# A change to a kernel

A Trainium2 kernel in Tile. Each change is traced through the code before it is run; then its result is given, and at the end why.

## The reference

~~~python
import numpy as np
import jax
import jax.numpy as jnp
def _softmax(x, axis=-1):
    return jax.nn.softmax(x, axis=axis)
def _gelu(x):
    return jax.nn.gelu(x, approximate=True)
def _silu(x):
    return jax.nn.silu(x)
def _sigmoid(x):
    return jax.nn.sigmoid(x)
def _layernorm(x, axis=-1, eps=1e-5):
    m = jnp.mean(x, axis=axis, keepdims=True)
    v = jnp.var(x, axis=axis, keepdims=True)
    return (x - m) / jnp.sqrt(v + eps)
def _scatter_add(tgt, idx, src, axis=0):
    return tgt.at[idx].add(src)
def _segment_sum(src, seg, n):
    return jax.ops.segment_sum(src, seg, n)
kernel_name = 'mk_conv_preact_d2_conv_nchw256_f5fdcb'
def setup_inputs(seed: int = 0):
    np.random.seed(seed)
    _w = jnp.asarray
    def _rec_inputs():
        import jax
        import jax.numpy as jnp
        _gk = jax.random.key(seed)
        x = -0.0002023 + 1 * jax.random.normal(jax.random.fold_in(_gk, 1), (8, 256, 56, 56), jnp.float32)
        return x
    x = _rec_inputs()
    def _L0_conv_setup():
        import jax, jax.numpy as jnp
        import numpy as np
        K = 7
        PAD = 3
        G = 16
        key = jax.random.key(seed)
        ks = jax.random.split(key, 5)
        B, C, H, W = (8, 256, 56, 56)
        Cr = C // 4
        return {'x': jax.random.normal(ks[0], (B, C, H, W), dtype=jnp.float32), 'w_reduce': jax.random.normal(ks[1], (Cr, C), dtype=jnp.float32) * 0.05, 'b_reduce': jax.random.normal(ks[2], (Cr,), dtype=jnp.float32) * 0.05, 'w_span': jax.random.normal(ks[3], (K * K * G, Cr), dtype=jnp.float32) * 0.05, 'b_span': jax.random.normal(ks[4], (K * K * G,), dtype=jnp.float32) * 0.05}
    _L0_conv_all = _L0_conv_setup()
    _L0_conv_in = {k: v for k, v in _L0_conv_all.items() if k in ('w_reduce', 'b_reduce', 'w_span', 'b_span', )}
    del _L0_conv_all
    def _L1_conv_setup():
        import jax, jax.numpy as jnp
        import numpy as np
        from jax import lax
        BN_EPS = 1e-05
        def ternary_quantize(x):
            mx, mn = (jnp.max(x), jnp.min(x))
            lo = mn + (mx - mn) / 3
            hi = mx - (mx - mn) / 3
            return jnp.where(x < lo, -1.0, jnp.where(x > hi, 1.0, 0.0)).astype(x.dtype)
        def noised_tri_conv(x, w):
            tw = w - jnp.mean(w)
            tq = ternary_quantize(tw)
            out = lax.conv_general_dilated(x, tq, window_strides=(1, 1), padding=((1, 1), (1, 1)), dimension_numbers=('NCHW', 'OIHW', 'NCHW'))
            center = tq[:, :, 1, 1]
            extra = lax.stop_gradient(jnp.einsum('bchw,oc->bohw', x, center))
            return out + extra
        def batch_norm_train(x, gamma, beta):
            mean = jnp.mean(x, axis=(0, 2, 3), keepdims=True)
            var = jnp.var(x, axis=(0, 2, 3), keepdims=True)
            xhat = (x - mean) * lax.rsqrt(var + BN_EPS)
            return xhat * gamma[None, :, None, None] + beta[None, :, None, None]
        key = jax.random.key(seed)
        k = jax.random.split(key, 7)
        C = 256
        x = jax.random.normal(k[0], (16, C, 56, 56), dtype=jnp.float32)
        w1 = jax.random.normal(k[1], (C, C, 3, 3), dtype=jnp.float32) * 0.05
        w2 = jax.random.normal(k[2], (C, C, 3, 3), dtype=jnp.float32) * 0.05
        g1 = jax.random.uniform(k[3], (C,), dtype=jnp.float32, minval=0.5, maxval=1.5)
        b1 = jax.random.normal(k[4], (C,), dtype=jnp.float32) * 0.1
        g2 = jax.random.uniform(k[5], (C,), dtype=jnp.float32, minval=0.5, maxval=1.5)
        b2 = jax.random.normal(k[6], (C,), dtype=jnp.float32) * 0.1
        return {'x': x, 'w1': w1, 'w2': w2, 'g1': g1, 'b1': b1, 'g2': g2, 'b2': b2}
    _L1_conv_all = _L1_conv_setup()
    _L1_conv_in = {k: v for k, v in _L1_conv_all.items() if k in ('w1', 'w2', 'g1', 'b1', 'g2', 'b2', )}
    del _L1_conv_all
    return {
        "x": x,
        "L0_conv_w_reduce": _L0_conv_in["w_reduce"],
        "L0_conv_b_reduce": _L0_conv_in["b_reduce"],
        "L0_conv_w_span": _L0_conv_in["w_span"],
        "L0_conv_b_span": _L0_conv_in["b_span"],
        "L1_conv_w1": _L1_conv_in["w1"],
        "L1_conv_w2": _L1_conv_in["w2"],
        "L1_conv_g1": _L1_conv_in["g1"],
        "L1_conv_b1": _L1_conv_in["b1"],
        "L1_conv_g2": _L1_conv_in["g2"],
        "L1_conv_b2": _L1_conv_in["b2"],
    }
def reference(x, L0_conv_w_reduce, L0_conv_b_reduce, L0_conv_w_span, L0_conv_b_span, L1_conv_w1, L1_conv_w2, L1_conv_g1, L1_conv_b1, L1_conv_g2, L1_conv_b2):
    import jax
    import jax.numpy as jnp
    def _L0_conv_ref(x, w_reduce, b_reduce, w_span, b_span):
        import jax, jax.numpy as jnp
        import numpy as np
        K = 7
        PAD = 3
        G = 16
        B, C, H, W = x.shape
        ker = jnp.einsum('bchw,oc->bohw', x, w_reduce) + b_reduce[None, :, None, None]
        ker = jnp.einsum('bchw,oc->bohw', ker, w_span) + b_span[None, :, None, None]
        ker = ker.reshape(B, G, 1, K * K, H, W)
        xp = jnp.pad(x, ((0, 0), (0, 0), (PAD, PAD), (PAD, PAD)))
        patches = jnp.stack([xp[:, :, i:i + H, j:j + W] for i in range(K) for j in range(K)], axis=2)
        patches = patches.reshape(B, G, C // G, K * K, H, W)
        out = (ker * patches).sum(axis=3)
        return out.reshape(B, C, H, W)
    def _L1_conv_ref(x, w1, w2, g1, b1, g2, b2):
        import jax, jax.numpy as jnp
        import numpy as np
        from jax import lax
        BN_EPS = 1e-05
        def ternary_quantize(x):
            mx, mn = (jnp.max(x), jnp.min(x))
            lo = mn + (mx - mn) / 3
            hi = mx - (mx - mn) / 3
            return jnp.where(x < lo, -1.0, jnp.where(x > hi, 1.0, 0.0)).astype(x.dtype)
        def noised_tri_conv(x, w):
            tw = w - jnp.mean(w)
            tq = ternary_quantize(tw)
            out = lax.conv_general_dilated(x, tq, window_strides=(1, 1), padding=((1, 1), (1, 1)), dimension_numbers=('NCHW', 'OIHW', 'NCHW'))
            center = tq[:, :, 1, 1]
            extra = lax.stop_gradient(jnp.einsum('bchw,oc->bohw', x, center))
            return out + extra
        def batch_norm_train(x, gamma, beta):
            mean = jnp.mean(x, axis=(0, 2, 3), keepdims=True)
            var = jnp.var(x, axis=(0, 2, 3), keepdims=True)
            xhat = (x - mean) * lax.rsqrt(var + BN_EPS)
            return xhat * gamma[None, :, None, None] + beta[None, :, None, None]
        out1 = noised_tri_conv(x, w1)
        out1 = batch_norm_train(out1, g1, b1)
        out1 = jax.nn.relu(out1)
        out2 = noised_tri_conv(out1, w2)
        out2 = batch_norm_train(out2, g2, b2)
        return jax.nn.relu(out1 + out2)
    def _gn(v, G=32, eps=1e-5):
        B_, C_, H_, W_ = v.shape
        g = v.reshape(B_, G, C_ // G, H_, W_)
        m = jnp.mean(g, axis=(2, 3, 4), keepdims=True)
        s = jnp.var(g, axis=(2, 3, 4), keepdims=True)
        return ((g - m) / jnp.sqrt(s + eps)).reshape(v.shape)
    def _ln_c(v, eps=1e-6):
        m = jnp.mean(v, axis=1, keepdims=True)
        s = jnp.var(v, axis=1, keepdims=True)
        return (v - m) / jnp.sqrt(s + eps)
    def _ln_t(v, eps=1e-5):
        m = jnp.mean(v, axis=-1, keepdims=True)
        s = jnp.var(v, axis=-1, keepdims=True)
        return (v - m) / jnp.sqrt(s + eps)
    def _to_tokens(v):
        B_, C_, H_, W_ = v.shape
        return v.reshape(B_, C_, H_ * W_).transpose(0, 2, 1)
    def _from_tokens(t, like):
        B_, C_, H_, W_ = like.shape
        return t.transpose(0, 2, 1).reshape(B_, C_, H_, W_)
    x = x + _L0_conv_ref(_gn(x), L0_conv_w_reduce, L0_conv_b_reduce, L0_conv_w_span, L0_conv_b_span)
    x = x + _L1_conv_ref(_gn(x), L1_conv_w1, L1_conv_w2, L1_conv_g1, L1_conv_b1, L1_conv_g2, L1_conv_b2)
    return x
~~~

## The kernel

This version passes the check below. Parts that the changes do not touch are left out, as marked.

~~~python
from contextlib import ExitStack
import concourse.bass as bass
import concourse.tile as tile
from concourse import mybir, bass_isa
from concourse._compat import with_exitstack
F32 = mybir.dt.float32
F32R = mybir.dt.float32r
AF = mybir.ActivationFunctionType
ALU = mybir.AluOpType
AX = mybir.AxisListType
PSUM = bass.MemoryType.PSUM
DRAM = bass.MemoryType.DRAM
P = 128
B, C, H, W = 8, 256, 56, 56
HW = H * W
CT = C // P
K, PAD, G = 7, 3, 16
KK = K * K
CR = C // 4
GN_EPS = 1e-5
BN_EPS = 1e-5
CH = P // 2
NCQ = C // CH
GQ = G // NCQ
GP = GQ // 2
HH = H // 2
NHW = HH * W
PY, PX = 3, 8
TY, TX = 10, W // PX
NP = PY * PX
NT = 2 * (TY - 1) * TX
NE = 2 * TX
QY, QX = PY + K - 1, PX + K - 1
NQ = QY * QX
LEAD = (PY - 1) * QX + PX - 1
WL = LEAD + NQ
NK = 4
NX = TX - NK
HQ = TY * PY + K - 1
RP = NK * P
SR = HH // 4
NSP = SR * QX
UNITS = ((0, 3, 0), (3, 3, 0), (6, 2, 0), (8, 4, 2), (12, 4, 1), (16, 4, 2), (20, 4, 1))
NU = GP * len(UNITS)
PER_ROW = (2, 1, 2, 1, 2, 1, 2, 1, 2, 0)
NQB = 4
QLEAD = 2
NCB = 4
NC = NHW // NCB
WT = 6
HT = H // 4 // 2
HR = 4 * HT
NH = HR * W
NM = HT * W
RAW = HR + 1
WP = W + 2
SCALE = 6.0
ORDER = (1, 2, 3, 4, 0, 5)
# ... lines 59 to 62 left out
):
    nc = tc.nc
    out = out.rearrange("b c h w -> b c (h w)")
    const = ctx.enter_context(tc.tile_pool(name="const", bufs=1))
    small = ctx.enter_context(tc.tile_pool(name="small", bufs=2))
    dram = ctx.enter_context(tc.tile_pool(name="dram", bufs=1, space=DRAM))
    def scratch(name):
        return [[dram.tile([P, HW], F32, tag=f"{name}_{b}_{t}", name=f"{name}_{b}_{t}")
                 for t in range(CT)] for b in range(B)]
    x1_d, y1_d, y2_d = scratch("x1d"), scratch("y1d"), scratch("y2d")
    wq_d = [dram.tile([P, WT * CT * 3 * C], F32, tag=f"wqd{i}", name=f"wqd{i}") for i in range(2)]
    xt_d = [[dram.tile([HQ * QX, RP], F32, tag=f"xtd{i}_{c}", name=f"xtd{i}_{c}")
             for c in range(NCQ)] for i in range(2)]
    def const_tile(shape, name):
        return const.tile(shape, F32, tag=name, name=name)
    def loaded(shape, name, src):
        t_ = const_tile(shape, name)
        nc.scalar.dma_start(t_, src)
        return t_
    grp_sb = loaded([P, P], "grp_sb", grp)
    g1_sb, b1_sb, g2_sb, b2_sb = (
# ... lines 84 to 86 left out
    nc1, nc2 = (const_tile([P, CT], name) for name in ("nc1", "nc2"))
    mv2 = const_tile([P, B, NCQ, 2], "mv2")
    gn2h = const_tile([P, B, NCQ, 2], "gn2h")
    gn2 = const_tile([P, B, CT, 2], "gn2")
    def rstd_of(var, eps, name):
        n = var.shape[1]
        ve = small.tile([P, n], F32, tag=f"rs_ve{n}", name=f"ve_{name}")
        nc.vector.tensor_scalar(ve, var, eps, None, ALU.add)
        sq = small.tile([P, n], F32, tag=f"rs_sq{n}", name=f"sq_{name}")
        nc.scalar.activation(sq, ve, AF.Sqrt)
        r0 = small.tile([P, n], F32, tag=f"rs_r0{n}", name=f"r0_{name}")
        nc.vector.reciprocal(r0, sq)
        e = small.tile([P, n], F32, tag=f"rs_e{n}", name=f"e_{name}")
# ... lines 100 to 102 left out
        r = small.tile([P, n], F32, tag=f"rs_r{n}", name=f"r_{name}")
        nc.vector.tensor_tensor(r, r0, e, ALU.mult)
        return r
    def image_stats(st, xt, j):
        nc.vector.bn_stats(st[:, j, :], xt[:, j * NC:(j + 1) * NC])
    def group_norm_params(mv, dst, psum_tile, name):
        n = mv.shape[1]
        ps = psum_tile(f"gnp_{name}")
        nc.tensor.matmul(ps[:, :2 * n], grp_sb, mv.rearrange("p n s -> p (n s)"),
                         start=True, stop=True)
        yield
        gm = small.tile([P, n, 2], F32, tag=f"gn_gm{n}", name=f"gm_{name}")
        nc.vector.tensor_copy(gm.rearrange("p n s -> p (n s)"), ps[:, :2 * n])
        d = small.tile([P, n], F32, tag=f"gn_d{n}", name=f"d_{name}")
        nc.vector.tensor_tensor(d, mv[:, :, 0], gm[:, :, 0], ALU.subtract)
        nc.vector.tensor_tensor(d, d, d, ALU.mult)
        ps2 = psum_tile(f"gnp2_{name}")
        nc.tensor.matmul(ps2[:, :n], grp_sb, d, start=True, stop=True)
        yield
        var = small.tile([P, n], F32, tag=f"gn_var{n}", name=f"var_{name}")
        nc.vector.tensor_tensor(var, ps2[:, :n], gm[:, :, 1], ALU.add)
        rs = rstd_of(var, GN_EPS, name)
        nc.vector.tensor_copy(dst[:, :, 0], rs)
        nc.vector.scalar_tensor_tensor(dst[:, :, 1], gm[:, :, 0], -1.0, rs, ALU.mult, ALU.mult)
    def batch_norm_params(stats, shift, gamma, beta, name):
        mv = small.tile([P, CT, 2], F32, tag="bn_mv", name=f"bmv_{name}")
        nc.vector.tensor_reduce(mv, stats, AX.X, ALU.add)
        nc.vector.tensor_scalar(mv, mv, 1.0 / (B * HW), None, ALU.mult)
        d = small.tile([P, CT], F32, tag="bn_d", name=f"bd_{name}")
        nc.vector.tensor_tensor(d, mv[:, :, 0], mv[:, :, 0], ALU.mult)
# ... lines 133 to 139 left out
        nc.vector.tensor_tensor(bi, beta, bi, ALU.subtract)
        return sc, bi
    def quantize(dst, w_dram, qp, psum_tile, name):
        nf = CT * 9 * C
        def col(n):
            return qp.tile([P, 1], F32, tag=n, name=f"{n}_{name}")
        ones = qp.tile([P, P], F32, tag="ones", name=f"ones_{name}")
        nc.vector.memset(ones, 1.0)
        w = qp.tile([P, 3, CT, 3, C], F32, tag="w", name=f"w_{name}")
        u = qp.tile([P, WT, CT, 3, C], F32, tag="u", name=f"u_{name}")
        g1 = qp.tile([P, CT, 3, C], F32, tag="g1", name=f"g1_{name}")
# ... lines 151 to 157 left out
        nc.vector.tensor_reduce(mn, flat, AX.X, ALU.min)
        nc.vector.tensor_scalar(mn, mn, -1.0, None, ALU.mult)
        amx, amn = col("amx"), col("amn")
        nc.gpsimd.partition_all_reduce(amx, mx, P, bass_isa.ReduceOp.max)
        nc.gpsimd.partition_all_reduce(amn, mn, P, bass_isa.ReduceOp.max)
        ps = psum_tile(f"sum_{name}")
# ... lines 164 to 176 left out
        nc.vector.tensor_tensor(hi, amx, th, ALU.subtract)
        def row(v):
            return v.rearrange("p t k o -> p (t k o)")
        g = [row(u[:, 0]), row(g1), row(u[:, WT - 1])]
# ... lines 181 to 194 left out
    def conv_phase(stack, i, src_d, norm, stats, shift, dst_d):
        wqp = stack.enter_context(tc.tile_pool(name=f"wq{i}p", bufs=1))
        wq = wqp.tile([P, WT, CT, 3, C], F32R, tag="wq", name=f"wq_{i}")
        nc.sync.dma_start(wq.rearrange("p w t k o -> p (w t k o)").bitcast(F32), wq_d[i - 1])
        pad = stack.enter_context(tc.tile_pool(name=f"pad{i}", bufs=1))
        planes = stack.enter_context(tc.tile_pool(name=f"planes{i}", bufs=8))
        wk = stack.enter_context(tc.tile_pool(name=f"wk{i}", bufs=1))
        ps_c = stack.enter_context(tc.tile_pool(name=f"ps_c{i}", bufs=4, space=PSUM))
        xp = pad.tile([P, 4, CT, HT + 1, WP], F32, tag="xp", name=f"xp_{i}")
        nc.gpsimd.memset(xp, 0.0)
        def load(n):
            b, h = n // 2, n % 2
            raws = []
            for t in range(CT):
                raw = wk.tile([P, RAW * W], F32, tag=f"raw{t}", name=f"raw{i}_{n}_{t}")
                r0 = h * (H - RAW)
                nc.sync.dma_start(raw, src_d[b][t][:, r0 * W:(r0 + RAW) * W])
                raws.append(raw)
            return raws
        def temp(name, tag, bufs):
            return wk.tile([P, CT, HT * WP], F32, tag=tag, bufs=bufs, name=name)
        def transform(n, raws, out):
# ... lines 217 to 226 left out
            def d(k):
                return xp[:, k % 4, :, k // 4:k // 4 + HT, :].rearrange("p t r w -> p t (r w)")
            def lin(dst, x, c, y):
                nc.vector.scalar_tensor_tensor(dst, x, c, y, ALU.mult, ALU.add)
            def keep(k, r):
                hi, lo = (planes.tile([P, CT, HT * WP], F32R, tag=f"pl{j}",
                                      name=f"pl{i}_{n}_{k}_{j}") for j in range(2))
                nc.scalar.copy(hi, r)
                nc.vector.tensor_tensor(lo, r, hi.bitcast(F32), ALU.subtract)
                out[k] = [v.rearrange("p t (r w) -> p t r w", w=WP) for v in (hi, lo)]
            def tmp(name):
                return temp(f"{name}{i}_{n}", "ta", 4)
            def res(k):
                return temp(f"r{k}{i}_{n}", "tr", 4)
# ... lines 241 to 274 left out
        def statistics(n, y):
            if n == 0:
                mv = small.tile([P, CT, 2], F32, tag="sh_mv", name=f"sh_mv{i}")
                for to in range(CT):
                    st = small.tile([P, 6], F32, tag=f"sh_st{to}", name=f"sh_st{i}_{to}")
# ... lines 280 to 282 left out
            for to in range(CT):
                for j, f in enumerate((AF.Identity, AF.Square)):
                    dummy = wk.tile([P, NH], F32, tag="dummy", name=f"dummy{i}_{n}_{to}_{j}")
# ... lines 286 to 291 left out
        for _ in transform(0, raws, nxt):
            pass
        raws = load(1)
        for n in range(2 * B):
# ... lines 296 to 302 left out
            y = wk.tile([P, CT, NH], F32, tag="y", bufs=2, name=f"y{i}_{n}")
            yr = [y.rearrange("p o (r k w) -> p o k r w", k=4, w=W)[:, :, k] for k in range(4)]
            def row_of(k, x, c, z, op):
                for to in range(CT):
                    nc.vector.scalar_tensor_tensor(yr[k][:, to], x[:, to], c, z[:, to],
                                                   ALU.mult, op)
            def half(name):
                return wk.tile([P, CT, HT, W], F32, tag=name, name=f"{name}{i}_{n}")
            m = {}
            for k in ORDER:
                ps = ps_c.tile([P, CT, 512], F32, tag="conv", name=f"c{i}_{n}_{k}")
                for to in range(CT):
                    c, last = 0, CT * 3 * 2 - 1
                    for t in range(CT):
                        for dx in range(3):
                            for part in cur[k]:
                                nc.tensor.matmul(
                                    ps[:, to, :NM], wq[:, k, t, dx, to * P:(to + 1) * P],
                                    part[:, t, :, dx:dx + W], start=(c == 0), stop=(c == last))
                                c += 1
                m[k] = ps[:, :, :NM].rearrange("p o (r w) -> p o r w", w=W)
                next(done, None)
                if k in (2, 4):
                    e = half("e")
                    nc.scalar.copy(e, m[k])
                if k == 2:
                    s, d = half("s"), half("d")
                    nc.vector.tensor_tensor(s, m[1], e, ALU.add)
                    nc.vector.tensor_tensor(d, m[1], e, ALU.subtract)
                elif k == 4:
                    s2, d2 = half("s2"), half("d2")
                    nc.vector.tensor_tensor(s2, m[3], e, ALU.add)
# ... lines 335 to 337 left out
                    for z, z2, c in ((s, s2, 0.5), (d, d2, 4.0)):
                        flat, flat2 = (v.rearrange("p o r w -> p (o r w)") for v in (z, z2))
                        nc.vector.scalar_tensor_tensor(flat, flat2, c, flat,
                                                       ALU.mult, ALU.subtract)
                elif k == 0:
                    row_of(0, m[0], 1.5, s, ALU.add)
                elif k == 5:
                    row_of(3, m[5], 6.0, d, ALU.add)
                next(steps, None)
            for _ in steps:
                pass
# ... lines 349 to 351 left out
        for _ in done:
            pass
    with ExitStack() as ph1:
        ps_p = ph1.enter_context(tc.tile_pool(name="ps_p", bufs=2, space=PSUM))
        ps_a = ph1.enter_context(tc.tile_pool(name="ps_a", bufs=2, space=PSUM))
        def ps_tile(name):
            return ps_p.tile([P, 2, 512], F32, tag="ps", name=name)
        def ps_flat(name):
            return ps_tile(name).rearrange("p a f -> p (a f)")
        xpool = ph1.enter_context(tc.tile_pool(name="xpool", bufs=2 * NCQ - 1))
        fix = ph1.enter_context(tc.tile_pool(name="fix", bufs=1))
        work = ph1.enter_context(tc.tile_pool(name="work", bufs=2))
        def load_x(b, c, j):
            if j == 0:
                xs[b, c] = xpool.tile([P, NHW], F32, tag="x", name=f"x_{b}_{c}")
            part = slice(j * NHW // 2, (j + 1) * NHW // 2)
            nc.sync.dma_start(xs[b, c][:, part], x[b, c, :, part])
        def gn1_stats(b, c, j):
            if j == 0:
                gst1[c] = small.tile([P, NCB, 6], F32, tag="gn_st", name=f"st_{b}_{c}")
                if c == 0:
                    mvs[b] = small.tile([P, NCQ, 2], F32, tag="gn_mv", name=f"mv_{b}")
            image_stats(gst1[c], xs[b, c], j)
            if j == NCB - 1:
                nc.vector.bn_aggr(mvs[b][:, c, :], gst1[c].rearrange("p n s -> p (n s)"))
        def params(b):
            dst = small.tile([P, NCQ, 2], F32, tag="gn1", name=f"gn1_{b}")
            yield from group_norm_params(mvs.pop(b), dst, ps_flat, f"a{b}")
            ps = ps_flat(f"br_{b}")
            for c in range(NCQ):
                nc.vector.tensor_scalar(
                    wrn[:, c, :].rearrange("p (i r) -> p i r", i=2),
                    wr[:, c, :].unsqueeze(1).to_broadcast([P, 2, CR]),
                    dst[:, c, 0:1], None, ALU.mult)
                for i in range(2):
                    nc.tensor.matmul(ps[i * CR:(i + 1) * CR, :1], wr[:CH, c, :], dst[:CH, c, 1:2],
                                     start=(c == 0), stop=(c == NCQ - 1))
            edge = small.tile([P, 2, NCQ], F32, tag="gn1e", name=f"gn1e_{b}")
            for j in range(2):
                nc.vector.tensor_scalar(edge[:, j], dst[:, :, 1], side_sb[:, j:j + 1], None, ALU.mult)
            prm[b], prm_edge[b] = dst, edge
            yield
            nc.vector.tensor_tensor(brn, br, ps[:, :1], ALU.add)
        gst1, mvs = {}, {}
        prm, prm_edge, xs = {}, {}, {}
        for c in range(NCQ):
            for j in range(2):
                load_x(0, c, j)
        def fixed(shape, name, src=None):
            t_ = fix.tile(shape, F32, tag=name, name=name)
            if src is not None:
                nc.scalar.dma_start(t_, src)
            return t_
        ident_sb = fixed([P, P], "ident_sb", ident)
        half_sb = fixed([P, 2], "half_sb", half)
        wr, wrn = fixed([P, NCQ, CR], "wr"), fixed([P, NCQ, 2 * CR], "wrn")
        br, brn = fixed([P, 1], "br"), fixed([P, 1], "brn")
        for j in range(2):
            nc.scalar.dma_start(br[j * CR:(j + 1) * CR, :], b_red)
            nc.scalar.dma_start(wr[j * CH:(j + 1) * CH], w_red.rearrange("(t p) o -> p t o", p=CH))
        wl = fixed([P, NCQ, GP, WL], "wl", w_line)
        bt = fixed([NQ, NCQ, GQ, NP], "bt", b_tile)
        kr = [fixed([P, PX, NT + (NE if py == 0 else 0)], f"kr{py}") for py in range(PY)]
        side_sb = fixed([P, 2], "side_sb", side)
        xn = fixed([P, NK, SR, QX], "xn")
        nc.gpsimd.memset(xn, 0.0)
        xe = [fixed([P, NX, HQ, QX], f"xe{i}") for i in range(2)]
# ... lines 419 to 421 left out
        for d in (d for ds in xt_d for d in ds):
            for r0, n in ((0, PAD), (PAD + HH, HQ - PAD - HH)):
                e = n * QX * RP // P
                nc.sync.dma_start(
                    bass.AP(d[:].tensor, d[:].offset + r0 * QX * RP, [[e, P], [1, e]]), zero[:, :e])
        def reduce(b, py):
            n = len(range(py, HH, PY))
            for i0 in range(0, n, TY // 2):
                m = min(TY // 2, n - i0)
                ps = ps_tile(f"pk_{b}_{py}_{i0}")
                r0 = i0 * PY + py
                for c in range(NCQ):
                    for h in range(2):
                        rows = slice(h * CH, (h + 1) * CH)
                        src = xs[b, c].rearrange("p (r w) -> p r w", w=W)
                        nc.tensor.matmul(ps[:, h, :m * W], wrn[rows, c, :],
                                         src[rows, r0:r0 + (m - 1) * PY + 1:PY, :],
                                         start=(c == 0), stop=(c == NCQ - 1))
                src = ps[:, :, :m * W].rearrange("p h (k x) -> p h x k", x=PX)
                whole = min(m, TY - 1 - i0)
                nc.scalar.activation(
                    kr[py][:, :, :NT].rearrange("p x (h k) -> p h x k", h=2)
                    [:, :, :, i0 * TX:(i0 + whole) * TX],
                    src[:, :, :, :whole * TX], AF.Identity, bias=brn)
                if whole < m:
                    nc.scalar.activation(
                        kr[py][:, :, NT:].rearrange("p x (h k) -> p h x k", h=2),
                        src[:, :, :, whole * TX:], AF.Identity, bias=brn)
        PLACES = ((PAD, 0, PX, 0), (0, PX - PAD, PAD, -1), (PAD + PX, 0, PAD, 1))
        def spread(dst, src, k0, nk, scale, bias):
            v = src.rearrange("p (r k j) -> p k r j", k=TX, j=PX)
            for x0, j0, n, d in PLACES:
                i, f = max(k0 + d, 0), min(k0 + d + nk, TX)
                nc.gpsimd.tensor_scalar(
                    dst[:, i - d - k0:f - d - k0, :, x0:x0 + n], v[:, i:f, :, j0:j0 + n],
                    scale, bias, ALU.mult, ALU.add)
        def surround(b, c):
            dst, p = xe[c % 2], prm[b]
            around = work.tile([P, 2, PAD * W], F32, tag="xa", name=f"xa_{b}_{c}")
            nc.sync.dma_start(around.rearrange("p s f -> p (s f)"), x_around[b, c])
            for part in (0, 1, None, 2, 3):
                if part is None:
                    for j, r0 in enumerate((0, PAD + HH)):
                        spread(dst[:, :, r0:r0 + PAD], around[:, j], NK, NX,
                               p[:, c, 0:1], prm_edge[b][:, j, c:c + 1])
                else:
                    r0 = part * SR
                    spread(dst[:, :, PAD + r0:PAD + r0 + SR], xs[b, c][:, r0 * W:(r0 + SR) * W],
                           NK, NX, p[:, c, 0:1], p[:, c, 1:2])
                yield
        def prep(b):
            for c in range(NCQ):
                d = xt_d[b % 2][c][:]
                def store(src, row, o=None, d=d):
                    n = src.shape[0]
                    if o is None:
                        src, to = src.rearrange("p k c -> p (k c)"), [[1, RP]]
                    else:
                        to = [[P, NK], [1, CH]]
                    nc.sync.dma_start(
                        bass.AP(d.tensor, d.offset + row * QX * RP + (o or 0), [[RP, n]] + to), src)
                for s in range(HH // SR):
                    spread(xn, xs[b, c][:, s * SR * W:(s + 1) * SR * W], 0, NK,
                           prm[b][:, c, 0:1], prm[b][:, c, 1:2])
                    yield
                    pt = ps_a.tile([P, 512], F32, tag="pt", name=f"pt_{b}_{c}_{s}")
                    for k in range(NK):
                        nc.tensor.transpose(pt[:NSP, k * P:(k + 1) * P],
                                            xn[:, k].rearrange("p r x -> p (r x)"), ident_sb)
                    stg = work.tile([P, NK, P], F32, tag="stg", name=f"stg_{b}_{c}_{s}")
                    nc.scalar.copy(stg[:NSP].rearrange("p k c -> p (k c)"), pt[:NSP, :RP])
                    tasks.append(lambda stg=stg, s=s: store(stg[:NSP], PAD + s * SR))
                    e = PAD * QX
                    if s == 0:
                        tasks.append(lambda stg=stg: store(stg[:e, :, CH:], PAD + HH, 0))
                    elif s == HH // SR - 1:
                        tasks.append(lambda stg=stg: store(stg[NSP - e:NSP, :, :CH], 0, CH))
                    yield
        tasks = []
        def transfer(n=1):
            while tasks and n:
                tasks.pop(0)()
                n -= 1
        def load_q(b, c, ty):
            q = qpool.tile([P, TX, P], F32, tag="q", name=f"q_{b}_{c}_{ty}")
            d = xt_d[b % 2][c][:]
            src = bass.AP(d.tensor, d.offset + PY * ty * QX * RP, [[RP, NQ], [1, RP]])
            nc.sync.dma_start(q[:NQ, :NK].rearrange("p k c -> p (k c)"), src)
            return q
        def transpose_q(b, c, ty):
            pt = ps_a.tile([P, 512], F32, tag="pt", name=f"ptq_{b}_{c}_{ty}")
            for k in range(NX):
                nc.tensor.transpose(
                    pt[:NQ, k * P:(k + 1) * P],
                    xe[c % 2][:, k, PY * ty:PY * ty + QY].rearrange("p r x -> p (r x)"), ident_sb)
            nc.scalar.copy(loads[b, c, ty][:NQ, NK:].rearrange("p k c -> p (k c)"),
                           pt[:NQ, :NX * P])
        def views(a):
            n = NT * GQ * NP
            return (a[:NQ, :n].rearrange("q (t f) -> q t f", t=NT),
                    a[:NQ, n:].rearrange("q (t f) -> q t f", t=NE))
        def generate(b, c, a):
            whole, rest = (v.rearrange("q t (g p) -> q g p t", g=GQ) for v in views(a))
            for u in range(NU):
                gp, (p0, n, na) = u // len(UNITS), UNITS[u % len(UNITS)]
                ps = ps_tile(f"pg_{b}_{c}_{u}")
                nt = NT + (NE if p0 < PX else 0)
                nv, g0 = n - na, 2 * gp
                order = list(range(nv, n)) + list(range(nv))
                for j in order:
                    py, px = (p0 + j) // PX, (p0 + j) % PX
                    o = LEAD - py * QX - px
                    for i in range(2):
                        rows = slice(i * CR, (i + 1) * CR)
                        if j < nv:
                            dst = ps[:NQ, i, j:nv * nt:nv]
                        else:
                            dst = ps[:NQ, i, j * nt:(j + 1) * nt]
                        nc.tensor.matmul(dst, wl[rows, c, gp, o:o + NQ], kr[py][rows, px, :],
                                         start=True, stop=True)
                for j in range(nv, n):
                    for i in range(2):
                        nc.scalar.activation(
                            whole[:, g0 + i, p0 + j], ps[:NQ, i, j * nt:(j + 1) * nt],
                            AF.Identity, bias=bt[:, c, g0 + i, p0 + j:p0 + j + 1])
                for dst, t0, t1 in ((whole, 0, NT), (rest, NT, nt)):
                    if t0 < t1:
                        nc.vector.tensor_tensor(
                            dst[:, g0:g0 + 2, p0:p0 + nv].rearrange("q g p t -> q g t p"),
                            ps[:NQ, :, t0 * nv:t1 * nv].rearrange("q i (t p) -> q i t p", p=nv),
                            bt[:, c, g0:g0 + 2, p0:p0 + nv].unsqueeze(2).to_broadcast(
                                [NQ, 2, t1 - t0, nv]),
                            ALU.add)
                if c == NCQ - 1 and b + 1 < B and gp == GP - 1 and p0 + n in (PX, 2 * PX, NP):
                    reduce(b + 1, (p0 + n) // PX - 1)
                yield
        def apply_row(b, c, a, ty):
            ps = ps_a.tile([P, 512], F32, tag="pa", name=f"pa_{b}_{c}_{ty}")
            q = loads.pop((b, c, ty))
            whole, rest = views(a)
            if ty < TY - 1:
                av, n, t0, t1 = whole, NP, ty * TX, (TY - 1 + ty) * TX
            else:
                av, n, t0, t1 = rest, PX, 0, TX
            for k in range(TX):
                for h, t in enumerate((t0, t1)):
                    for g in range(GP):
                        o = h * CH + g * 32
                        nc.tensor.matmul(ps[o:o + 32, k * 2 * n:(k + 1) * 2 * n],
                                         q[:NQ, k, o:o + 32],
                                         av[:, t + k, g * 2 * n:(g + 1) * 2 * n],
                                         start=True, stop=True)
            return ps, n
        def pick_out(b, c, ty, ps, n):
            even, odd = (ps[:, :TX * 2 * n].rearrange("c (k h p) -> c k h p", k=TX, h=2)
                         [:, :, h] for h in range(2))
            inv = work.tile([P, TX, NP], F32, tag="inv", bufs=3, name=f"inv_{b}_{c}_{ty}")
            iv = inv[:, :, :n]
            nc.scalar.activation(iv, even, AF.Copy, scale=half_sb[:, 0:1])
            nc.vector.scalar_tensor_tensor(iv, odd, half_sb[:, 1:2], iv, ALU.mult, ALU.add)
            y, m = ty * PY, n // PX
            xv = xs[b, c][:, y * W:(y + m) * W].rearrange("p (y t x) -> p y t x", t=TX, x=PX)
            nc.gpsimd.tensor_tensor(
                xv, xv, iv.rearrange("p t (y x) -> p y t x", x=PX), ALU.add)
        queue = [(b, c, ty) for b in range(B) for c in range(NCQ) for ty in range(TY)]
        loads = {}
        def prefetch():
            if queue:
                k = queue.pop(0)
                loads[k] = load_q(*k)
        def store_x1(b, c, h):
            nc.sync.dma_start(
                x1_d[b][c // 2][c % 2 * CH:(c % 2 + 1) * CH, h * NHW:(h + 1) * NHW],
                xs[b, c][h * CH:(h + 1) * CH])
        gst = {}
        def gn2_stats(b, c, ty):
            if ty == 1:
                gst[b, c] = (small.tile([P, NCB, 6], F32, tag="gn_st2", name=f"st2_{b}_{c}"), 0)
            st, j = gst[b, c]
            while j < NCB and ((j + 1) * NC <= ty * PY * W or ty == TY):
                image_stats(st, xs[b, c], j)
                j += 1
            gst[b, c] = (st, j)
            if ty == TY:
                nc.vector.bn_aggr(mv2[:, b, c, :], st.rearrange("p n s -> p (n s)"))
        newest = {}
        def pin(start=False):
            here = nc.cur_bb.bb.instructions
            fresh = []
            for i in reversed(here):
                if newest.get("all") is i:
                    break
                fresh.append(i)
            newest["all"] = here[-1]
            for i in reversed(fresh):
                if i.engine in newest and not start:
                    tc.add_manual_dep(
                        i, newest[i.engine].name,
                        mybir.DependencyInfo(mybir.DependencyClass.NoSync,
                                             mybir.DependencyReason.DATA),
                        reason="order of the text")
                newest[i.engine] = i
        for c in range(NCQ):
            for j in range(NCB):
                gn1_stats(0, c, j)
        for _ in params(0):
            pass
        for py in range(PY):
            reduce(0, py)
        for _ in prep(0):
            transfer(len(tasks))
        apool = ph1.enter_context(tc.tile_pool(name="apool", bufs=1))
        def matrices(m):
            return (apool if m % 2 == 0 else apool1).tile(
                [P, (NT * NP + NE * PX) * GQ], F32, tag=f"a{m % 2}", name=f"a_{m}")
        a_next = matrices(0)
        with tc.tile_pool(name="qp", bufs=1) as qp:
            quantize(wq_d[0], w1, qp, ps_flat, "w1")
            for _ in generate(0, 0, a_next):
                pass
            quantize(wq_d[1], w2, qp, ps_flat, "w2")
        apool1 = ph1.enter_context(tc.tile_pool(name="apool1", bufs=1))
        qpool = ph1.enter_context(tc.tile_pool(name="qpool", bufs=NQB))
        quarters = [(b, c) for b in range(B) for c in range(NCQ)]
        X_AT = (0, 1, 4, 5, 7, 8, 14, 15)
        STRIPS_AT = 23
        for _ in range(NQB):
            prefetch()
        for _ in surround(0, 0):
            pass
        rows = [(b, c, ty) for b, c in quarters for ty in range(TY)]
        for k in rows[:QLEAD]:
            transpose_q(*k)
        pin(start=True)
        last = None
        strips = iter(())
        for m, (b, c) in enumerate(quarters):
            a = a_next
            gen = iter(())
            if m + 1 < len(quarters):
                a_next = matrices(m + 1)
                gen = generate(*quarters[m + 1], a_next)
                around = surround(*quarters[m + 1])
            more = b + 1 < B
            for ty in range(TY):
                r = c * TY + ty
                if last is not None and ty in (2, 3):
                    store_x1(*last, ty - 2)
                elif more and r in X_AT:
                    load_x(b + 1, X_AT.index(r) // 2, X_AT.index(r) % 2)
                transfer(2)
                row = apply_row(b, c, a, ty)
                prefetch()
                if m * TY + ty + QLEAD < len(rows):
                    transpose_q(*rows[m * TY + ty + QLEAD])
                if more and r >= 20:
                    if r == 20:
                        norm = params(b + 1)
                    next(norm, None)
                if ty == 1 and last is not None:
                    gn2_stats(*last, TY)
                elif ty >= 2:
                    gn2_stats(b, c, ty - 1)
                if more and 4 <= r < 20:
                    gn1_stats(b + 1, (r - 4) // NCB, (r - 4) % NCB)
                pick_out(b, c, ty, *row)
                for _ in range(PER_ROW[ty]):
                    next(gen, None)
                if more and r == STRIPS_AT:
                    strips = prep(b + 1)
                next(strips, None)
                if ty % 2 == 0 and m + 1 < len(quarters):
                    next(around)
                pin()
            for _ in gen:
                pass
            last = b, c
        gn2_stats(*last, TY)
        for h in range(2):
            store_x1(*last, h)
        for _ in group_norm_params(mv2.rearrange("p b t s -> p (b t) s"),
                                   gn2h.rearrange("p b t s -> p (b t) s"), ps_flat, "gn2"):
            pass
        for h in range(2):
            rows = slice(h * CH, (h + 1) * CH)
            nc.vector.tensor_copy(gn2[rows], gn2h[rows, :, h::2, :])
    with ExitStack() as ph2:
        def norm_x1(dst, src, b, t):
            nc.scalar.activation(dst, src, AF.Identity,
                                 bias=gn2[:, b, t, 1:2], scale=gn2[:, b, t, 0:1])
        conv_phase(ph2, 1, x1_d, norm_x1, st1, nc1, y1_d)
    sc1, bi1 = batch_norm_params(st1, nc1, g1_sb, b1_sb, "bn1")
    with ExitStack() as ph3:
        def norm_y1(dst, src, b, t):
            nc.scalar.activation(dst, src, AF.Relu, bias=bi1[:, t:t + 1], scale=sc1[:, t:t + 1])
        conv_phase(ph3, 2, y1_d, norm_y1, st2, nc2, y2_d)
    sc2, bi2 = batch_norm_params(st2, nc2, g2_sb, b2_sb, "bn2")
    with tc.tile_pool(name="fin", bufs=2) as fin:
        for b in range(B):
            for t in range(CT):
                y1 = fin.tile([P, HW], F32, tag="y1", name=f"y1f_{b}_{t}")
                nc.sync.dma_start(y1, y1_d[b][t])
                y2 = fin.tile([P, HW], F32, tag="y2", name=f"y2f_{b}_{t}")
                nc.sync.dma_start(y2, y2_d[b][t])
                x1 = fin.tile([P, HW], F32, tag="x1", bufs=3, name=f"x1f_{b}_{t}")
# ... lines 727 to 732 left out
def kernel(x, L0_conv_w_reduce, L0_conv_b_reduce, L0_conv_w_span, L0_conv_b_span,
# ... lines 734 to 737 left out
    def per_channel(v):
        return np.ascontiguousarray(np.asarray(v).reshape(CT, P).T)
    def conv_weight(w):
        return np.ascontiguousarray(np.asarray(w).reshape(C, C, 9).transpose(1, 2, 0))
    def by_quarter(v):
        return np.ascontiguousarray(v.reshape(B, NCQ, CH, 2, -1).transpose(0, 1, 3, 2, 4)
                                    .reshape(B, NCQ, P, -1))
    xh = np.asarray(x)
    around = np.zeros((B, C, 2, 2, PAD, W), np.float32)
# ... lines 747 to 759 left out
    ins = {
# ... lines 761 to 772 left out
        "grp": np.tile(np.kron(np.eye(CH // 8), np.full((8, 8), 1.0 / 16.0)),
# ... lines 774 to 780 left out
    for name, a in ins.items():
        arrays[f"in_{name}"] = a
        args.append(nc.dram_tensor(f"in_{name}", a.shape, mybir.dt.from_np(a.dtype),
                                   kind="ExternalInput").ap())
    args.append(nc.dram_tensor("out_y", (B, C, H, W), F32, kind="ExternalOutput").ap())
# ... lines 786 to 790 left out
~~~

## The check

Each version is built for the chip and then run in the instruction-level simulator with its race detector on. The run must end, and the outputs must be finite and agree with the reference within bounds. A version can fail by a data race, a semaphore race, a deadlock, NaN or inf, wrong values, a read of memory that it has not written, or a refusal by the build. The simulator fills memory that was never written with NaN and refuses most reads of bytes that still belong to an earlier tile. Tile gives a tile its slot at its first write; tiles of one tag take their slots in the order in which the code first writes them, while other ready work may be reordered; a deadlock over slots is found when the kernel is built.

## Change 1, to the kernel above

~~~diff
--- before.py
+++ after.py
@@ -42,9 +42,9 @@
 NSP = SR * QX
 UNITS = ((0, 3, 0), (3, 3, 0), (6, 2, 0), (8, 4, 2), (12, 4, 1), (16, 4, 2), (20, 4, 1))
 NU = GP * len(UNITS)
-PER_ROW = (2, 1, 2, 1, 2, 1, 2, 1, 2, 0)
+PER_STEP = (3, 3, 3, 3, 2)
+NS = len(PER_STEP)
 NQB = 4
-QLEAD = 2
 NCB = 4
 NC = NHW // NCB
 WT = 6
@@ -116,6 +116,7 @@
         d = small.tile([P, n], F32, tag=f"gn_d{n}", name=f"d_{name}")
         nc.vector.tensor_tensor(d, mv[:, :, 0], gm[:, :, 0], ALU.subtract)
         nc.vector.tensor_tensor(d, d, d, ALU.mult)
+        yield
         ps2 = psum_tile(f"gnp2_{name}")
         nc.tensor.matmul(ps2[:, :n], grp_sb, d, start=True, stop=True)
         yield
@@ -356,6 +357,8 @@
         ps_a = ph1.enter_context(tc.tile_pool(name="ps_a", bufs=2, space=PSUM))
         def ps_tile(name):
             return ps_p.tile([P, 2, 512], F32, tag="ps", name=name)
+        def ps_one(name):
+            return ps_a.tile([P, 512], F32, tag="pt", name=name)
         def ps_flat(name):
             return ps_tile(name).rearrange("p a f -> p (a f)")
         xpool = ph1.enter_context(tc.tile_pool(name="xpool", bufs=2 * NCQ - 1))
@@ -376,20 +379,22 @@
                 nc.vector.bn_aggr(mvs[b][:, c, :], gst1[c].rearrange("p n s -> p (n s)"))
         def params(b):
             dst = small.tile([P, NCQ, 2], F32, tag="gn1", name=f"gn1_{b}")
-            yield from group_norm_params(mvs.pop(b), dst, ps_flat, f"a{b}")
-            ps = ps_flat(f"br_{b}")
+            yield from group_norm_params(mvs.pop(b), dst, ps_one, f"a{b}")
             for c in range(NCQ):
                 nc.vector.tensor_scalar(
                     wrn[:, c, :].rearrange("p (i r) -> p i r", i=2),
                     wr[:, c, :].unsqueeze(1).to_broadcast([P, 2, CR]),
                     dst[:, c, 0:1], None, ALU.mult)
-                for i in range(2):
-                    nc.tensor.matmul(ps[i * CR:(i + 1) * CR, :1], wr[:CH, c, :], dst[:CH, c, 1:2],
-                                     start=(c == 0), stop=(c == NCQ - 1))
             edge = small.tile([P, 2, NCQ], F32, tag="gn1e", name=f"gn1e_{b}")
             for j in range(2):
                 nc.vector.tensor_scalar(edge[:, j], dst[:, :, 1], side_sb[:, j:j + 1], None, ALU.mult)
             prm[b], prm_edge[b] = dst, edge
+            yield
+            ps = ps_one(f"br_{b}")
+            for c in range(NCQ):
+                for i in range(2):
+                    nc.tensor.matmul(ps[i * CR:(i + 1) * CR, :1], wr[:CH, c, :], dst[:CH, c, 1:2],
+                                     start=(c == 0), stop=(c == NCQ - 1))
             yield
             nc.vector.tensor_tensor(brn, br, ps[:, :1], ALU.add)
         gst1, mvs = {}, {}
@@ -484,7 +489,7 @@
                     spread(xn, xs[b, c][:, s * SR * W:(s + 1) * SR * W], 0, NK,
                            prm[b][:, c, 0:1], prm[b][:, c, 1:2])
                     yield
-                    pt = ps_a.tile([P, 512], F32, tag="pt", name=f"pt_{b}_{c}_{s}")
+                    pt = ps_one(f"pt_{b}_{c}_{s}")
                     for k in range(NK):
                         nc.tensor.transpose(pt[:NSP, k * P:(k + 1) * P],
                                             xn[:, k].rearrange("p r x -> p (r x)"), ident_sb)
@@ -496,7 +501,6 @@
                         tasks.append(lambda stg=stg: store(stg[:e, :, CH:], PAD + HH, 0))
                     elif s == HH // SR - 1:
                         tasks.append(lambda stg=stg: store(stg[NSP - e:NSP, :, :CH], 0, CH))
-                    yield
         tasks = []
         def transfer(n=1):
             while tasks and n:
@@ -509,7 +513,7 @@
             nc.sync.dma_start(q[:NQ, :NK].rearrange("p k c -> p (k c)"), src)
             return q
         def transpose_q(b, c, ty):
-            pt = ps_a.tile([P, 512], F32, tag="pt", name=f"ptq_{b}_{c}_{ty}")
+            pt = ps_one(f"ptq_{b}_{c}_{ty}")
             for k in range(NX):
                 nc.tensor.transpose(
                     pt[:NQ, k * P:(k + 1) * P],
@@ -595,7 +599,7 @@
                 xs[b, c][h * CH:(h + 1) * CH])
         gst = {}
         def gn2_stats(b, c, ty):
-            if ty == 1:
+            if (b, c) not in gst:
                 gst[b, c] = (small.tile([P, NCB, 6], F32, tag="gn_st2", name=f"st2_{b}_{c}"), 0)
             st, j = gst[b, c]
             while j < NCB and ((j + 1) * NC <= ty * PY * W or ty == TY):
@@ -643,55 +647,58 @@
         apool1 = ph1.enter_context(tc.tile_pool(name="apool1", bufs=1))
         qpool = ph1.enter_context(tc.tile_pool(name="qpool", bufs=NQB))
         quarters = [(b, c) for b in range(B) for c in range(NCQ)]
-        X_AT = (0, 1, 4, 5, 7, 8, 14, 15)
-        STRIPS_AT = 23
+        rows = [(b, c, ty) for b, c in quarters for ty in range(TY)]
+        STATS_AT, PARAMS_AT, STRIPS_AT = 2, 10, 12
         for _ in range(NQB):
             prefetch()
         for _ in surround(0, 0):
             pass
-        rows = [(b, c, ty) for b, c in quarters for ty in range(TY)]
-        for k in rows[:QLEAD]:
+        for k in rows[:NQB]:
             transpose_q(*k)
         pin(start=True)
         last = None
-        strips = iter(())
+        strips = norm = iter(())
         for m, (b, c) in enumerate(quarters):
             a = a_next
-            gen = iter(())
+            gen = around = iter(())
             if m + 1 < len(quarters):
                 a_next = matrices(m + 1)
                 gen = generate(*quarters[m + 1], a_next)
                 around = surround(*quarters[m + 1])
             more = b + 1 < B
-            for ty in range(TY):
-                r = c * TY + ty
-                if last is not None and ty in (2, 3):
-                    store_x1(*last, ty - 2)
-                elif more and r in X_AT:
-                    load_x(b + 1, X_AT.index(r) // 2, X_AT.index(r) % 2)
+            for s in range(NS):
+                n = c * NS + s
+                if more and n == PARAMS_AT:
+                    norm = params(b + 1)
+                if more and n == STRIPS_AT:
+                    strips = prep(b + 1)
+                if more and n < 2 * NCQ:
+                    load_x(b + 1, n // 2, n % 2)
                 transfer(2)
-                row = apply_row(b, c, a, ty)
-                prefetch()
-                if m * TY + ty + QLEAD < len(rows):
-                    transpose_q(*rows[m * TY + ty + QLEAD])
-                if more and r >= 20:
-                    if r == 20:
-                        norm = params(b + 1)
+                step = [(ty, apply_row(b, c, a, ty)) for ty in (2 * s, 2 * s + 1)]
+                for _ in step:
+                    prefetch()
+                if last is not None and s == 0:
+                    for h in range(2):
+                        store_x1(*last, h)
+                if last is not None and s == 1:
+                    gn2_stats(*last, TY)
+                if s > 0:
+                    gn2_stats(b, c, 2 * s)
+                if more and STATS_AT <= n < STATS_AT + 2 * NCQ:
+                    for j in range(2 * (n - STATS_AT), 2 * (n - STATS_AT) + 2):
+                        gn1_stats(b + 1, j // NCB, j % NCB)
+                for ty, row in step:
+                    pick_out(b, c, ty, *row)
+                for _ in range(PER_STEP[s]):
+                    next(gen, None)
+                for k in rows[(m * NS + s) * 2 + NQB:(m * NS + s) * 2 + NQB + 2]:
+                    transpose_q(*k)
+                next(strips, None)
+                for _ in range((2, 2, 1, 0, 0)[s]):
+                    next(around, None)
+                for _ in range(2):
                     next(norm, None)
-                if ty == 1 and last is not None:
-                    gn2_stats(*last, TY)
-                elif ty >= 2:
-                    gn2_stats(b, c, ty - 1)
-                if more and 4 <= r < 20:
-                    gn1_stats(b + 1, (r - 4) // NCB, (r - 4) % NCB)
-                pick_out(b, c, ty, *row)
-                for _ in range(PER_ROW[ty]):
-                    next(gen, None)
-                if more and r == STRIPS_AT:
-                    strips = prep(b + 1)
-                next(strips, None)
-                if ty % 2 == 0 and m + 1 < len(quarters):
-                    next(around)
                 pin()
             for _ in gen:
                 pass
~~~

### Trace

1. The hunks, in diff order.
 - Constants: `PER_ROW` and `QLEAD` go; `PER_STEP = (3, 3, 3, 3, 2)` and `NS = 5` arrive.
 - `group_norm_params`: one more `yield` before the second matmul.
 - `ps_one`: a `[P, 512]` tile of tag `pt` in `ps_a`, now used by `params`, `prep` and `transpose_q`.
 - `params`: its three PSUM tiles move from tag `ps` to `pt`; the `br` matmuls move after `prm` is set, behind a new `yield`.
 - `prep`: the `yield` after the `tasks.append` lines is removed.
 - `gn2_stats`: the tile is created when its key is absent, not at `ty == 1`.
 - Main loop: five steps of two rows per quarter; new times for `load_x`, `store_x1`, statistics, `params`, `prep`, `surround` and the transposes.

2. Constants. `GQ = 4`, `GP = 2`, `NU = 14`, and 3+3+3+3+2 = 14, so each `generate` receives all its units. `SR = 7`, `NSP = 98`, `HQ = 36`, `QX = 14`, `NQ = 126`.

3. PSUM. `ps_p` takes 2 x 2 banks; `ps_a` takes 2 for `pt` and 2 for `pa`, so 8 in all, unchanged. Each `params` tile is written and read before another `pt` tile comes in text: the matmul and `tensor_copy` at n = 10, `ps2` and `var` at 11, `br` and the `brn` add at 12. The two `br` groups use partitions 0-63 and 64-127. The Trainium skill's PSUM page makes the zero region the bank times the quadrants written, so neither `start` clears the other's bits.

4. Does `reduce(b + 1, ...)` come before its parameters? It runs at units 9, 11 and 13 of `generate(b, 3)`, that is n = 13, 13, 14. `wrn` and `prm` are written at n = 11 and `brn` at n = 12. `STRIPS_AT = 12` also follows `prm`. The order holds.

5. Input loads and statistics. `load_x` runs at n = 0..7 and `gn1_stats` at n = 2..9; quarter 3 is loaded at 6 and 7 and read at 8 and 9. `xpool` has 7 slots. At n = 6 `load_x(b + 1, 3, 0)` needs the slot of `xs[b, 0]`, whose last reader, `gn2_stats(*last, TY)`, is later in the same step. Can that lock? The load is on the sync queue and the reader on vector; `pin` chains each engine only with itself. That reader needs the `pick_out` results of n = 4 and earlier vector work, none of it behind this load. `store_x1` of that tile is at n = 5. There is no cycle.

6. Two rows per step. The `pa` tag has 2 slots; both rows are written, then both `pick_out` calls release them. Four `q` tiles: two are consumed by `apply_row`, then two are prefetched. `rows[:NQB]` are transposed before the loop, and step t transposes rows 2t+4 and 2t+5, already in `loads`. The first transpose of the next quarter is at s = 3, while `surround` gets 2+2+1 = 5 advances by s = 2. The `xe` parity holds: the other buffer's last transposes were at s = 2 of the previous quarter.

7. `gn2_stats`: at step s the argument is 2s, and rows through 2s-1 have been updated. ty = 4 gives 672 columns and one block of 392; ty = 8 gives 1344 and three blocks. The rest follows with `TY` in the next quarter. Correct.

8. `prep` with one `yield` per strip. For b + 1 the spreads run at n = 12..19 and then 0..7. Quarter 0's last strip is transposed at n = 16 and transferred at n = 17, while its first `load_q` is at n = 18. Timing alone is satisfactory. At most two tasks are outstanding when `transfer(2)` runs, so `stg` with 2 slots suffices.

9. Which destination do the delayed tasks use? The task is `tasks.append(lambda stg=stg, s=s: store(stg[:NSP], PAD + s * SR))`. `stg` and `s` are bound as defaults; `store` is not. It is a free variable of the `prep` frame, looked up when the lambda runs. `def store(src, row, o=None, d=d)` is executed anew for every `c`, with that quarter's `d = xt_d[b % 2][c][:]`.

10. Before the change, the removed `yield` came right after the appends, so a transfer ran while `store` still belonged to `c`. Trace of `prep(0)` now: c = 0, s = 0 spreads and yields; on resume it transposes, appends two tasks, spreads s = 1 and yields; the transfer runs with c = 0's `store`, correctly. At s = 3 it spreads and yields; on resume it transposes and appends two tasks. With no yield the inner loop ends, `c` becomes 1, `d` and `store` are rebound, strip 0 of c = 1 is spread, and only then does it yield. `transfer(len(tasks))` now calls c = 1's `store`.

11. So strip 3 of c = 0 goes to `xt_d[0][1]`, rows `PAD + 21 = 24` to 30, and its halo copy to row 0 of that tile. The same shift occurs for c = 1 to 2 and 2 to 3. For c = 3 the generator ends; two tasks remain and run at the first `transfer(2)` with `store` still c = 3's, which is right. In later batches the transfer also follows the rebinding, so the fault repeats.

12. What is then in `xt_d[0][0]`? The zero fill covers `(0, PAD)` and `(PAD + HH, HQ - PAD - HH)`: rows 0-2 and 31-35. Strips 0, 1 and 2 cover rows 3-23. Strip 0's halo goes to rows 31-33. Rows 24-30 have no writer in any batch, since no earlier quarter shifts into c = 0. `xt_d[1][0]` has the same hole.

13. First reader: `load_q(0, 0, ty)` takes 126 rows from `PY * ty * QX`, i.e. image rows 3ty to 3ty+8. ty = 5 ends at row 23; ty = 6 covers 18-26 and meets the hole. The DMA brings the NaN fill of rows 24-26 into `q[:NQ, :NK]`. `apply_row` contracts over all `NQ` partitions, so every output column of those k blocks becomes NaN. `pick_out` multiplies by `half_sb` and adds into `xs[0, 0]`; a zero scale does not remove NaN. It then reaches `gn2_stats` and `x1_d`.

14. Weighing. Slots, PSUM and the order of parameters close. The late-bound `store` fails on every schedule. c = 1..3 would also receive a neighbour's strip or lose a halo, but the unwritten rows of c = 0 are read first. The source is DRAM never written; it is a single tile of its own tag and belongs to no earlier tile, so a NaN fill being carried on is expected rather than a refusal. The forecast is NaN on the way, with a report of the unwritten read itself as the alternative.

Verdict before the run: it produces NaN or inf (chance of passing: 3 in 100).

### Result

The version produced NaN or inf.

~~~text
NonfiniteError: xtd0_0_113 has 21504 nan elements, 33.33333333333333%
~~~

## Trying a fix

Steps 9 to 13 found this fault. `xtd0_0_113` is `xt_d[0][0]`. The 21504 NaNs are 3 * QX * RP = 3 * 14 * 512, image rows 24 to 26; 33.33% is of the NQ * RP = 126 * 512 elements that the `load_q` read covers at ty = 6.

~~~diff
--- before.py
+++ after.py
@@ -496,10 +496,10 @@
                     stg = work.tile([P, NK, P], F32, tag="stg", name=f"stg_{b}_{c}_{s}")
                     nc.scalar.copy(stg[:NSP].rearrange("p k c -> p (k c)"), pt[:NSP, :RP])
-                    tasks.append(lambda stg=stg, s=s: store(stg[:NSP], PAD + s * SR))
+                    tasks.append(lambda stg=stg, s=s, store=store: store(stg[:NSP], PAD + s * SR))
                     e = PAD * QX
                     if s == 0:
-                        tasks.append(lambda stg=stg: store(stg[:e, :, CH:], PAD + HH, 0))
+                        tasks.append(lambda stg=stg, store=store: store(stg[:e, :, CH:], PAD + HH, 0))
                     elif s == HH // SR - 1:
-                        tasks.append(lambda stg=stg: store(stg[NSP - e:NSP, :, :CH], 0, CH))
+                        tasks.append(lambda stg=stg, store=store: store(stg[NSP - e:NSP, :, :CH], 0, CH))
         tasks = []
         def transfer(n=1):
~~~

Each task now keeps the `store` of its own quarter, and that `store` keeps its `d`, so strip 3 fills rows 24 to 30 and the halo of its own tile. Tile counts and instruction order stay. Quarter 3's last two tasks run at the first `transfer(2)`, well before its first `load_q`. What remains is a second fault behind the first, such as the wait for the seventh `x` slot at n = 6; the recount finds no cycle. Chance of passing: 88 in 100.

The patched version passed the check.

The run confirms the patch as a whole; it was not run on a chip. The patch cures the fault and gives up no part of the change. Binding in the strip 0 halo lambda only guards: those tasks already ran under the right `store`.

The forecast's "wait for the seventh `x` slot" is wrong: `bufs=2 * NCQ - 1` gives 7 slots, and in the first batch `load_x(b + 1, 3, 0)` opens the eighth tile, waiting for the slot of `xs[b, 0]`.

## Why change 1 failed

The rule is Python's closure lookup, read from the code: a free name in a lambda is looked up when the lambda runs, and only names bound as defaults are fixed when it is made.

The starting kernel has the same late-bound lambda; its `yield` after the appends let `transfer` run while `store` still belonged to that quarter. A chip would be harmed too: the built program itself stores to the wrong tile and reads unwritten DRAM (not run).

The trace in hindsight. Steps 9 to 13 decided it, and they hold; the patched version, which changes only the binding of `store`, passes.

The doubt left in step 14, NaN carried on or a report of the unwritten read, is settled for the report: the message names NaN in `xtd0_0`, the source tile, and no tile that the read fills. The later spread through `apply_row` is not shown by the run. Step 14's second effect, misdirected strips for the other quarters, has the same cause and goes with it, but step 14 draws it too wide. Quarters 1 and 2 would keep a neighbour's strip and a neighbour's halo; quarter 3 would be overwritten by its own before its first `load_q`, and the halo that stays missing is that of c = 0, where rows 0 to 2 keep the zero fill. The pass also bears out the closing of slots, PSUM and the order of parameters.

To carry over. When a `yield` is removed from a generator that queues lambdas, list each lambda's free names and check whether the generator rebinds any of them before the queue is drained, above all where the outer loop advances.
